# A change to a kernel

A Trainium2 kernel in raw Bass. Each change is traced through the code before it is run; then its result is given, and at the end why.

## The inputs

The reference program's inputs, by name, type and shape:

~~~text
x: float32 [8, 512, 512]
ctx_1024: float32 [8, 512, 512]
g_xattn: float32 [1]
g_ffn: float32 [1]
L0_xattn_Wq: float32 [1024, 512]
L0_xattn_bq: float32 [1024]
L0_xattn_Wk: float32 [1024, 512]
L0_xattn_bk: float32 [1024]
L0_xattn_Wv: float32 [1024, 512]
L0_xattn_bv: float32 [1024]
L0_xattn_Wo: float32 [512, 1024]
L0_ffn_w1: float32 [2048, 512]
L0_ffn_conv_w: float32 [2048, 1, 3]
L0_ffn_conv_b: float32 [2048]
L0_ffn_w2: float32 [512, 2048]
~~~

## The kernel

This version passes the check below. Parts that the changes do not touch are left out, as marked.

~~~python
from contextlib import ExitStack
import concourse.bass as bass
from concourse import mybir
P = 128
ALU = mybir.AluOpType
ACT = mybir.ActivationFunctionType
F32 = mybir.dt.float32
F32R = mybir.dt.float32r
BF16 = mybir.dt.bfloat16
AX_X = mybir.AxisListType.X
NB, S, D = 8, 512, 512
H, DK = 16, 64
HD = H * DK
F = 2048
DC = D // P
TC = S // P
NP = H // 2
FC = F // P
UP_AHEAD = 6
WP = 4
LN_EPS = 1e-5
QUANT_EPS = 1e-5
ROUND = 1.5 * 2.0**23
STAGES = 3
UNITS = 2 * H
TASKS = []
for _p in range(NP):
    TASKS.append((4 * _p, 1, "K", (_p + 1) % NP, (_p + 1) // NP))
    TASKS.append((4 * _p + 2, 1, "Q", (_p + 1) % NP, (_p + 1) // NP))
    TASKS.append((4 * _p + 3, 1, "V", (_p + 2) % NP, (_p + 2) // NP))
TASKS += [(27, 0, "X", 0, 1), (28, 0, "X", 1, 1), (29, 0, "X", 2, 1), (29, 1, "X", 3, 1)]
SPLIT_CTX = {24: (0, 1), 25: (2,), 26: (3,)}
TASKS.sort(key=lambda t: t[:2])
FIRST_TASKS = [t for t in TASKS if t[4] == 1]
NFIRST, NTASKS = len(FIRST_TASKS), len(TASKS)
class Batch:
    def __init__(self, b, first=False, last=False, two_ahead=True):
        self.b, self.first, self.last, self.two_ahead = b, first, last, two_ahead
    def upto(self, per_batch, n):
        return self.b * per_batch + n
def wait(eng, sem, value):
    if isinstance(value, int) and value <= 0:
        return
    eng.wait_ge(sem, value)
def wait_apart(eng, sem, value):
    eng.wait_ge(sem, value)
    eng.nop(nofuse=True)
def over_batches(eng, body):
    body(Batch(0, first=True))
    with eng.Fori(1, NB - 1) as b:
        body(Batch(b))
    body(Batch(NB - 1, last=True))
def attention_pass(nc, x, ctx_t, wq_t, wk_t, wv_t, bq, bk, bv, ident_dram, context_dram):
    with ExitStack() as stack:
        def sb(name, shape, dt):
            return stack.enter_context(nc.sbuf_tensor(name, shape, dt))
        def sem(name):
            return stack.enter_context(nc.semaphore(name))
        scores = stack.enter_context(nc.psum_tensor("scores", [P, 2, 2, S], F32))
        turned = stack.enter_context(nc.psum_tensor("turned", [P, 2, TC, P], F32))
        proj = stack.enter_context(nc.psum_tensor("proj", [P, S], F32))
        out_acc = stack.enter_context(nc.psum_tensor("out_acc", [P, S], F32))
        weights = {}
        for name in ("v", "k", "q"):
            weights[name] = (sb(f"w{name}H", [P, DC, HD], F32R), sb(f"w{name}L", [P, DC, HD], F32R))
        xnH, xnL = sb("xnH", [P, DC, S], F32R), sb("xnL", [P, DC, S], F32R)
        ctH, ctL = sb("ctH", [P, DC, S], F32R), sb("ctL", [P, DC, S], F32R)
        x_sb = sb("x_sb", [P, TC, D], F32)
        ct_raw = sb("ct_raw", [P, 2, S], F32)
        qHL = sb("qHL", [P, 2, 2, S], F32R)
        kHH = sb("kHH", [P, 2, 2, S], F32R)
        kL = sb("kL", [P, 2, S], F32R)
        vHL = sb("vHL", [P, 2, TC, 4, 2, DK], F32R)
        probs = sb("probs", [P, 2, 2, S], F32)
        ptH, ptL = sb("ptH", [P, TC, S], F32R), sb("ptL", [P, TC, S], F32R)
        low_rows = sb("low_rows", [DK, S], F32)
        context = sb("context", [P, 2, S], F32)
        ident = sb("ident_sb", [P, P], F32)
        bq_sb, bk_sb, bq8 = sb("bq_sb", [P, NP], F32), sb("bk_sb", [P, NP], F32), sb("bq8", [P, NP], F32)
        bv_sb = sb("bv_sb", [DK, H], F32)
        stats, mean_var = sb("stats", [P, TC, 6], F32), sb("mean_var", [P, TC, 2], F32)
        var_eps, rstd, minus_half = sb("var_eps", [P, TC], F32), sb("rstd", [P, TC], F32), sb("minus_half", [P, TC], F32)
        neg_max, row_sum, inv_sum = sb("neg_max", [P, 2, 2], F32), sb("row_sum", [P, 2, 2], F32), sb("inv_sum", [P, 2, 2], F32)
        consts_in = sem("consts_in")
        half_set, bias_scaled = sem("half_set"), sem("bias_scaled")
        stage_in = [sem(f"stage_in{i}") for i in range(STAGES)]
        weight_high, weight_low = sem("weight_high"), sem("weight_low")
        x_in = sem("x_in")
        ct_in = [sem("ct_in0"), sem("ct_in1")]
        ct_high, ct_low = sem("ct_high"), sem("ct_low")
        stats_done, var_done, rstd_done, xn_done = sem("stats_done"), sem("var_done"), sem("rstd_done"), sem("xn_done")
        mean_done = sem("mean_done")
        task_done, task_high, task_low = sem("task_done"), sem("task_high"), sem("task_low")
        k_copied = [sem("k_copied0"), sem("k_copied1")]
        scores_done, max_done, exp_done = sem("scores_done"), sem("max_done"), sem("exp_done")
        inv_done, probs_done = sem("inv_done"), sem("probs_done")
        turned_done, pt_high, pt_low = sem("turned_done"), sem("pt_high"), sem("pt_low")
        pv_done, low_rows_done, context_done = sem("pv_done"), sem("low_rows_done"), sem("context_done")
        stored = [sem("stored0"), sem("stored1")]
        def stage(i):
            i %= STAGES
            return (probs[:, i] if i < 2 else context[:]).rearrange("p a s -> p (a s)")
        order = [(w, c) for w in ("v", "k", "q") for c in range(DC)]
        arrived = {"v": DC, "k": 2 * DC, "q": 3 * DC}
        w_dram = {"q": wq_t, "k": wk_t, "v": wv_t}
        w_scale = {"q": float(DK) ** -0.5, "k": 1.0, "v": 1.0}
        def scores_first(u):
            return u % 4 == 2
        def max_first(u):
            return u % 4 == 1
        def task_count(bt, n):
            return bt.upto(NTASKS, NFIRST + n + 1)
        def tasks_of(bt, u, part):
            return [(n, t[2], t[3], t[4]) for n, t in enumerate(TASKS)
                    if t[0] == u and t[1] == part and not (bt.last and t[4])]
        def done_tasks(bt, kind, which):
            for n, t in enumerate(TASKS):
                if t[2:4] == (kind, which):
                    if t[4] == 0:
                        return task_count(bt, n)
                    if bt.first:
                        return FIRST_TASKS.index(t) + 1
                    return bt.upto(NTASKS, NFIRST + n + 1 - NTASKS)
        def pt_tile(pt, u, q):
            t = 2 * (u % 2) + q
            return pt[:, :, t * P:(t + 1) * P]
        def v_part(which, part):
            t = 2 * (which % 2)
            return vHL[:, which // 2 % 2, t:t + 2, :, part, :]
        def free_v(eng, bt, which, ahead):
            if bt is not None:
                wait(eng, pv_done, bt.upto(H, ahead * H + 4 * (which // 2) - 4))
        def free_pair(eng, bt, which, ahead):
            if bt is not None:
                wait(eng, scores_done, bt.upto(UNITS, ahead * UNITS + 4 * (which - 1)))
        block = stack.enter_context(nc.Block())
        @block.sync
        def _(sp):
            sp.dma_start(x_sb[:], x[0].rearrange("(t p) d -> p t d", p=P)).then_inc(x_in, 16)
            sp.dma_start(ident[:], ident_dram).then_inc(consts_in, 16)
            sp.dma_start(bq_sb[:], bq).then_inc(consts_in, 16)
            sp.dma_start(bk_sb[:], bk).then_inc(consts_in, 16)
            sp.dma_start(bv_sb[:], bv).then_inc(consts_in, 16)
            for i, (w, c) in enumerate(order):
                wait(sp, weight_low, i + 1 - STAGES)
                sp.dma_start(stage(i), w_dram[w][c * P:(c + 1) * P, :]).then_inc(stage_in[i % STAGES], 16)
                if i < 2:
                    sp.dma_start(ct_raw[:, i], ctx_t[0, i * P:(i + 1) * P, :]).then_inc(ct_in[i], 16)
            for c in (2, 3):
                wait(sp, ct_low, c - 1)
                sp.dma_start(ct_raw[:, c % 2], ctx_t[0, c * P:(c + 1) * P, :]).then_inc(ct_in[c % 2], 16)
            def copy_k(bt, count, pair, ahead):
                sp.wait_ge(task_high, count)
                a = pair % 2
                sp.dma_start(kHH[64:128, a, 0].bitcast(F32), kHH[0:64, a, 0].bitcast(F32)).then_inc(k_copied[a], 16)
                sp.dma_start(kHH[0:64, a, 1].bitcast(F32), kHH[64:128, a, 1].bitcast(F32)).then_inc(k_copied[a], 16)
            copy_k(None, [t[2] for t in FIRST_TASKS].index("K") + 1, 0, 0)
            def body(bt):
                for u in range(UNITS):
                    if not bt.last:
                        if u == 2:
                            sp.wait_ge(task_done, done_tasks(bt, "X", TC - 1))
                            sp.dma_start(x_sb[:], x[bt.b + 1].rearrange("(t p) d -> p t d", p=P)).then_inc(x_in, 16)
                        if u in (4, 5):
                            sp.wait_ge(ct_low, bt.upto(DC, u - 1))
                            sp.dma_start(ct_raw[:, u % 2], ctx_t[bt.b + 1, (u - 4) * P:(u - 3) * P, :]).then_inc(ct_in[u % 2], 16)
                        if u == 25:
                            for c in (2, 3):
                                sp.wait_ge(ct_low, bt.upto(DC, DC + c - 1))
                                sp.dma_start(ct_raw[:, c % 2], ctx_t[bt.b + 1, c * P:(c + 1) * P, :]).then_inc(ct_in[c % 2], 16)
                    for n, kind, which, ahead in tasks_of(bt, u, 0) + tasks_of(bt, u, 1):
                        if kind == "K":
                            copy_k(bt, task_count(bt, n), which, ahead)
                    if u % 4 == 1 and not (bt.first and u == 1):
                        store(bt, u // 4 - 1)
                if bt.last:
                    store(bt, NP - 1)
            def store(bt, pair):
                sp.wait_ge(context_done, bt.upto(H, 2 * pair + 2))
                row = bt.b * NP + pair
                sp.dma_start(context_dram[row], context[:, pair % 2]).then_inc(stored[pair % 2], 16)
# ... lines 182 to 185 left out
        def _(pool):
            pool.memset(minus_half[:], -0.5).then_inc(half_set, 1)
            pool.wait_ge(half_set, 1)
            def inverse_deviation(n):
                pool.wait_ge(var_done, n + 1)
                pool.tensor_tensor(rstd[:], var_eps[:], minus_half[:], ALU.pow).then_inc(rstd_done, 1)
            def context_low(base, c):
                pool.wait_ge(ct_high, base + c + 1)
                pool.tensor_tensor(ctL[:, c], ct_raw[:, c % 2], ctH[:, c].bitcast(F32), ALU.subtract).then_inc(ct_low, 1)
            def normalise(bt, u):
                for q in range(2):
                    if q == 0:
                        wait_apart(pool, inv_done, bt.upto(UNITS, u + 1))
                    tile = probs[:, u % 2, q]
                    pool.tensor_scalar(tile, tile, inv_sum[:, u % 2, q:q + 1], 1.0, ALU.mult, ALU.mult).then_inc(probs_done, 1)
            inverse_deviation(0)
            for c in range(DC):
                context_low(0, c)
            def body(bt):
                for u in range(UNITS):
                    normalise(bt, u)
                    if not bt.last:
                        if u == 14:
                            inverse_deviation(bt.b + 1)
                        for c in SPLIT_CTX.get(u, ()):
                            context_low(bt.b * DC + DC, c)
            over_batches(pool, body)
        @block.scalar
        def _(act):
            def copy_scaled(out, in_, scale):
                return act.activation(out, in_, ACT.Copy, scale=scale)
            def context_high(base, c, count):
                act.wait_ge(ct_in[c % 2], base * 8 + 16 * (c // 2 + 1))
                if count is not None:
                    act.wait_ge(task_done, count)
                act.copy(ctH[:, c], ct_raw[:, c % 2]).then_inc(ct_high, 1)
            def high_part(bt, count, kind, which, ahead):
                act.wait_ge(task_done, count)
                if kind == "X":
                    dst = xnH[:, :, which * P:(which + 1) * P]
                    act.copy(dst, proj[:].rearrange("p (c q) -> p c q", c=DC)).then_inc(task_high, 1)
                elif kind == "V":
                    free_v(act, bt, which, ahead)
                    act.copy(v_part(which, 0), proj[:].rearrange("p (t h d) -> p t h d", t=2, h=4)).then_inc(task_high, 1)
                else:
                    free_pair(act, bt, which, ahead)
                    dst, bias = (qHL, bq8) if kind == "Q" else (kHH, bk_sb)
                    a = which % 2
                    act.activation(dst[0:64, a, 0], proj[0:64], ACT.Identity, bias=bias[0:64, which:which + 1])
                    act.activation(dst[64:128, a, 1], proj[64:128], ACT.Identity, bias=bias[64:128, which:which + 1]).then_inc(task_high, 1)
            act.wait_ge(consts_in, 64)
            act.mul(bq8[:], bq_sb[:], w_scale["q"]).then_inc(bias_scaled, 1)
            for c in (0, 1):
                context_high(0, c, None)
            for i, (w, c) in enumerate(order):
                act.wait_ge(stage_in[i % STAGES], 16 * (i // STAGES + 1))
                copy_scaled(weights[w][0][:, c], stage(i), w_scale[w]).then_inc(weight_high, 1)
            for c in (2, 3):
                context_high(0, c, None)
            act.wait_ge(bias_scaled, 1)
            for n, t in enumerate(FIRST_TASKS):
                high_part(None, n + 1, t[2], t[3], 0)
            def exponentials(bt, u):
                act.wait_ge(max_done, bt.upto(UNITS, u + 1))
                wait(act, turned_done, bt.upto(2 * UNITS, 2 * u - 2))
                wait(act, inv_done, bt.upto(UNITS, u - 1))
                for q in range(2):
                    act.activation(probs[:, u % 2, q], scores[:, u % 2, q], ACT.Exp, bias=neg_max[:, u % 2, q:q + 1],
                                   accum_out=row_sum[:, u % 2, q:q + 1]).then_inc(exp_done, 1)
            def turned_high(bt, u):
                for q in range(2):
                    act.wait_ge(turned_done, bt.upto(2 * UNITS, 2 * u + q + 1))
                    if u % 2 == 0 and q == 0:
                        wait(act, pv_done, bt.upto(H, u // 2))
                    act.copy(pt_tile(ptH, u, q), turned[:, q]).then_inc(pt_high, 1)
            def upper_rows(bt, h):
                act.wait_ge(pv_done, bt.upto(H, h + 1))
                wait(act, context_done, bt.upto(H, h))
                act.copy(low_rows[:], out_acc[64:128]).then_inc(low_rows_done, 1)
            exponentials(Batch(0), 0)
            def body(bt):
                for u in range(UNITS):
                    if u % 2 == 1 and not (bt.first and u == 1):
                        upper_rows(bt, u // 2 - 1)
                    for n, kind, which, ahead in tasks_of(bt, u, 0):
                        high_part(bt, task_count(bt, n), kind, which, ahead)
                    if not (bt.first and u == 0):
                        turned_high(bt, u - 1)
                    for n, kind, which, ahead in tasks_of(bt, u, 1):
                        high_part(bt, task_count(bt, n), kind, which, ahead)
                    if not (bt.last and u == UNITS - 1):
                        exponentials(bt, u + 1)
                    if u in SPLIT_CTX and not bt.last:
                        last_reader = next(n for n, t in enumerate(TASKS) if t[2:] == ("K", NP - 1, 0))
                        for c in SPLIT_CTX[u]:
                            context_high(bt.b * DC + DC, c, task_count(bt, last_reader))
                if bt.last:
                    turned_high(bt, UNITS - 1)
# ... lines 284 to 286 left out
        def _(dve):
            def layer_norm_stats(n):
                dve.wait_ge(x_in, n * 16 + 16)
                for t in range(TC):
                    ins = dve.bn_stats(stats[:, t], x_sb[:, t])
                ins.then_inc(stats_done, 1)
                wait_apart(dve, stats_done, n + 1)
                for t in range(TC):
                    ins = dve.bn_aggr(mean_var[:, t], stats[:, t])
                ins.then_inc(mean_done, 1)
                dve.wait_ge(mean_done, n + 1)
                dve.tensor_scalar(var_eps[:], mean_var[:, :, 1], LN_EPS, None, ALU.add).then_inc(var_done, 1)
            def layer_norm(n):
                dve.wait_ge(rstd_done, n + 1)
                for t in range(TC):
                    dve.tensor_scalar(x_sb[:, t], x_sb[:, t], mean_var[:, t, 0:1], rstd[:, t:t + 1],
                                      ALU.subtract, ALU.mult).then_inc(xn_done, 1)
            def low_part(bt, count, kind, which, ahead):
                dve.wait_ge(task_high, count)
                if kind == "X":
                    cols = slice(which * P, (which + 1) * P)
                    dve.tensor_tensor(xnL[:, :, cols], proj[:].rearrange("p (c q) -> p c q", c=DC), xnH[:, :, cols].bitcast(F32),
                                      ALU.subtract).then_inc(task_low, 1)
                elif kind == "V":
                    for t in range(2):
                        src = proj[:, t * 4 * DK:(t + 1) * 4 * DK].rearrange("p (h d) -> p h d", h=4)
                        ins = dve.tensor_tensor(v_part(which, 1)[:, t], src, v_part(which, 0)[:, t].bitcast(F32), ALU.subtract)
                    ins.then_inc(task_low, 1)
                else:
                    a, p = which % 2, slice(which, which + 1)
                    lo, hi = slice(0, 64), slice(64, 128)
                    src, bias = (qHL, bq8) if kind == "Q" else (kHH, bk_sb)
                    dst = (qHL[hi, a, 0], qHL[lo, a, 1]) if kind == "Q" else (kL[lo, a], kL[hi, a])
                    for head, rows in ((0, lo), (1, hi)):
                        ins = dve.scalar_tensor_tensor(dst[head], proj[rows], bias[rows, p], src[rows, a, head].bitcast(F32),
                                                       ALU.add, ALU.subtract)
                    ins.then_inc(task_low, 1)
            layer_norm_stats(0)
            for i, (w, c) in enumerate(order):
                dve.wait_ge(weight_high, i + 1)
                dve.scalar_tensor_tensor(weights[w][1][:, c], stage(i), w_scale[w],
                                         weights[w][0][:, c].bitcast(F32), ALU.mult, ALU.subtract).then_inc(weight_low, 1)
                if i == 0:
                    layer_norm(0)
            for n, t in enumerate(FIRST_TASKS):
                low_part(None, n + 1, t[2], t[3], 0)
            def row_max(bt, u):
                dve.wait_ge(scores_done, bt.upto(UNITS, u + 1))
                wait(dve, exp_done, bt.upto(2 * UNITS, 2 * u - 2))
                dve.tensor_reduce(neg_max[:, u % 2], scores[:, u % 2], AX_X, ALU.max, negate=True).then_inc(max_done, 1)
            def inverse_sum(bt, u):
                dve.wait_ge(exp_done, bt.upto(2 * UNITS, 2 * u + 2))
                wait(dve, probs_done, bt.upto(2 * UNITS, 2 * u - 2))
                dve.reciprocal(inv_sum[:, u % 2], row_sum[:, u % 2]).then_inc(inv_done, 1)
            def turned_low(bt, u):
                for q in range(2):
                    dve.wait_ge(pt_high, bt.upto(2 * UNITS, 2 * u + q + 1))
                    dve.tensor_tensor(pt_tile(ptL, u, q), turned[:, q], pt_tile(ptH, u, q).bitcast(F32), ALU.subtract).then_inc(pt_low, 1)
            def add_context(bt, h):
                dve.wait_ge(low_rows_done, bt.upto(H, h + 1))
                if h % 2 == 0:
                    wait(dve, stored[h // 2 % 2], bt.upto(16 * NP // 2, 16 * (h // 4)))
                rows = slice(64 * (h % 2), 64 * (h % 2) + 64)
                dve.scalar_tensor_tensor(context[rows, h // 2 % 2], out_acc[0:64], bv_sb[:, h % H:h % H + 1], low_rows[:],
                                         ALU.add, ALU.add).then_inc(context_done, 1)
            row_max(Batch(0), 0)
            def body(bt):
                for u in range(UNITS):
                    inverse_sum(bt, u)
                    for n, kind, which, ahead in tasks_of(bt, u, 0):
                        low_part(bt, task_count(bt, n), kind, which, ahead)
                    if max_first(u):
                        row_max(bt, u + 1)
                    if not (bt.first and u == 0):
                        turned_low(bt, u - 1)
                    if not max_first(u) and not (bt.last and u == UNITS - 1):
                        row_max(bt, u + 1)
                    for n, kind, which, ahead in tasks_of(bt, u, 1):
                        low_part(bt, task_count(bt, n), kind, which, ahead)
                    if u % 2 == 1 and not (bt.first and u == 1):
                        add_context(bt, u // 2 - 1)
                    if not bt.last and u == 10:
                        layer_norm_stats(bt.b + 1)
                    if not bt.last and u == 16:
                        layer_norm(bt.b + 1)
                if bt.last:
                    turned_low(bt, UNITS - 1)
                    add_context(bt, H - 1)
            over_batches(dve, body)
        @block.tensor
        def _(pe):
            def terms(high_low_a, high_low_b):
                (aH, aL), (bH, bL) = high_low_a, high_low_b
                return (aH, bH), (aL, bH), (aH, bL)
            def project(bt, count, kind, which, ahead, half=None):
                if half != 1:
                    wait(pe, task_high, count - 1)
                    wait(pe, task_low, count - 1)
                if kind == "X":
                    pe.wait_ge(xn_done, which + 1 if bt is None else bt.upto(TC, TC + which + 1))
                    for c in range(DC):
                        mm = pe.transpose(proj[:, c * P:(c + 1) * P], x_sb[:, which, c * P:(c + 1) * P], ident[:])
                elif kind == "V":
                    if ahead or bt is None:
                        pe.wait_ge(ct_low, DC if bt is None else bt.upto(DC, 2 * DC))
                    v = which // 2
                    for i in range(2):
                        t = 2 * (which % 2) + i
                        out = proj[:, i * 4 * DK:(i + 1) * 4 * DK]
                        n = 0
                        for c in range(DC):
                            for a, b in terms((ctH, ctL), weights["v"]):
                                mm = pe.matmul(out, a[:, c, t * P:(t + 1) * P], b[:, c, v * 4 * DK:(v + 1) * 4 * DK],
                                               start=(n == 0), stop=(n == 3 * DC - 1))
                                n += 1
                else:
                    chunks = range(DC) if half is None else range(half * DC // 2, (half + 1) * DC // 2)
                    n = 3 * chunks[0]
                    for c in chunks:
                        for a, b in terms(weights[kind.lower()], (xnH, xnL) if kind == "Q" else (ctH, ctL)):
                            mm = pe.matmul(proj[:], a[:, c, which * P:(which + 1) * P], b[:, c], start=(n == 0), stop=(n == 3 * DC - 1))
                            n += 1
                if half != 0:
                    mm.then_inc(task_done, 1)
            pe.wait_ge(consts_in, 64)
            for n, t in enumerate(FIRST_TASKS):
                if t[2] in "VKQ":
                    pe.wait_ge(weight_low, arrived[t[2].lower()])
                project(None, n + 1, t[2], t[3], 0)
            def score(bt, u):
                h = u // 2
                head, a = h % 2, h // 2 % 2
                wait(pe, exp_done, bt.upto(2 * UNITS, 2 * u - 2))
                if u % 4 == 0:
                    pe.wait_ge(task_low, task_upto(bt, "Q", h // 2))
                    pe.wait_ge(k_copied[a], bt.upto(32 * NP // 2, 32 * (h // 4 + 1)))
                rows = slice(64 * head, 64 * head + 64)
                for q in range(2):
                    cols = slice((2 * (u % 2) + q) * P, (2 * (u % 2) + q + 1) * P)
                    out = scores[:, u % 2, q]
                    pe.matmul(out, qHL[:, a, head, cols], kHH[:, a, head], start=True, stop=False)
                    mm = pe.matmul(out, qHL[rows, a, head, cols], kL[rows, a], start=False, stop=True)
                mm.then_inc(scores_done, 1)
            def task_upto(bt, kind, which):
                n = next(n for n, t in enumerate(TASKS) if t[2:4] == (kind, which % NP))
                return task_count(bt, n) if which == NP else done_tasks(bt, kind, which)
            def turn(bt, u):
                for q in range(2):
                    pe.wait_ge(probs_done, bt.upto(2 * UNITS, 2 * u + q + 1))
                    wait(pe, pt_high, bt.upto(2 * UNITS, 2 * u + q - 1))
                    wait(pe, pt_low, bt.upto(2 * UNITS, 2 * u + q - 1))
                    for c in range(TC):
                        mm = pe.transpose(turned[:, q, c], probs[:, u % 2, q, c * P:(c + 1) * P], ident[:])
                    mm.then_inc(turned_done, 1)
            def weigh(bt, h):
                pe.wait_ge(pt_high, bt.upto(2 * UNITS, 4 * h + 4))
                pe.wait_ge(pt_low, bt.upto(2 * UNITS, 4 * h + 4))
                if h % 4 == 0:
                    pe.wait_ge(task_low, done_tasks(bt, "V", 2 * (h // 4) + 1))
                wait(pe, context_done, bt.upto(H, h))
                for c in range(TC):
                    v = vHL[:, h // 4 % 2, c, h % 4].rearrange("p a d -> p (a d)")
                    pe.matmul(out_acc[:], v, ptH[:, c], start=(c == 0), stop=False)
                    mm = pe.matmul(out_acc[:], v, ptL[:, c], start=False, stop=(c == TC - 1))
                mm.then_inc(pv_done, 1)
            score(Batch(0, first=True), 0)
            def body(bt):
                for u in range(UNITS):
                    if u % 2 == 1 and not (bt.first and u == 1):
                        weigh(bt, u // 2 - 1)
                    if scores_first(u):
                        score(bt, u + 1)
                        for n, kind, which, ahead in tasks_of(bt, u, 1):
                            project(bt, task_count(bt, n), kind, which, ahead, 0)
                    if not (bt.first and u == 0):
                        turn(bt, u - 1)
                    for n, kind, which, ahead in tasks_of(bt, u, 0):
                        project(bt, task_count(bt, n), kind, which, ahead)
                    if not scores_first(u) and not (bt.last and u == UNITS - 1):
                        score(bt, u + 1)
                    for n, kind, which, ahead in tasks_of(bt, u, 1):
# ... lines 468 to 472 left out
def mlp_pass(nc, x, context_dram, wo_t, w1_t, w2_t, conv_w, conv_b, g_xattn, g_ffn, ident_dram, ident16_dram, out):
    with ExitStack() as stack:
        def sb(name, shape, dt):
            return stack.enter_context(nc.sbuf_tensor(name, shape, dt))
        def sem(name):
            return stack.enter_context(nc.semaphore(name))
        down_acc = stack.enter_context(nc.psum_tensor("down_acc", [P, TC, D], F32))
        wo_acc = stack.enter_context(nc.psum_tensor("wo_acc", [P, D], F32))
        up_acc = stack.enter_context(nc.psum_tensor("up_acc", [P, 2, S], F32))
        misc = stack.enter_context(nc.psum_tensor("misc", [P, S], F32))
# ... lines 483 to 497 left out
        ident, ident16, ones = sb("ident_m", [P, P], F32), sb("ident16_m", [P, P], BF16), sb("ones", [P, P], F32)
# ... lines 499 to 525 left out
        WO_AFTER = {UP_AHEAD + t + 1: t for t in range(1, TC)}
        ADD_AFTER = {UP_AHEAD + 1 + t: t for t in range(TC)}
        QUANTISE_AFTER = {UP_AHEAD + 2 + t: t for t in range(TC)}
        TURN_AFTER = {UP_AHEAD + 3 + t: t for t in range(TC)}
        SPLIT_AFTER = {11: (0, 1), 12: (2, 3), 13: (4, 5)}
        SPLIT_LAST = (6, 7)
        OUT_AT = FC - TC
# ... lines 533 to 535 left out
        def over_batches2(eng, body):
            body(Batch(0, first=True), 0)
            with eng.Fori(0, (NB - 4) // 2) as two:
                body(Batch(two * 2 + 1), 1)
                body(Batch(two * 2 + 2), 0)
            body(Batch(NB - 3), 1)
            body(Batch(NB - 2, two_ahead=False), 0)
            body(Batch(NB - 1, last=True, two_ahead=False), 1)
        @block.sync
        def _(sp):
            def load_context(n, c):
                wait(sp, c_low, n * NP + c - 1)
                sp.dma_start(c_raw[:, c % 2], context_dram[n * NP + c]).then_inc(c_in[c % 2], 16)
            def load_x(n, par, t):
                rows = x[n].rearrange("(t p) d -> t p d", p=P)
                sp.dma_start(x1[:, par, t], rows[t]).then_inc(x_in[t], 16)
            w1_stage = stage.rearrange("p (c f) -> p c f", c=DC)
            w2_stage = stage.rearrange("p (c d) -> p c d", c=FC)
            sp.dma_start(gates[:, 0:1], g_xattn).then_inc(consts_in, 16)
            sp.dma_start(gates[:, 1:2], g_ffn).then_inc(consts_in, 16)
            for c in range(WP):
                sp.dma_start(w1_stage[:, c], w1_t[c * P:(c + 1) * P, :]).then_inc(w_in[c], 16)
            sp.dma_start(ident[:], ident_dram).then_inc(consts_in, 16)
            sp.dma_start(ident16[:], ident16_dram).then_inc(consts_in, 16)
            sp.dma_start(taps[:], conv_w).then_inc(consts_in, 16)
# ... lines 561 to 576 left out
            def body(bt, par):
                if bt.two_ahead:
                    for c in range(NP):
                        load_context(bt.b + 2, c)
                for t in range(TC):
                    sp.wait_ge(out_done, bt.upto(TC, t + 1))
                    rows = out[bt.b].rearrange("(t p) d -> t p d", p=P)
                    sp.dma_start(rows[t], act_out[:, OUT_AT + t]).then_inc(stored[t], 16)
                    if bt.two_ahead:
                        load_x(bt.b + 2, par, t)
# ... lines 587 to 595 left out
            def context_low(n, c):
                pool.wait_ge(c_high, n * NP + c + 1)
                pool.tensor_tensor(cL[:, c], c_raw[:, c % 2], cH[:, c].bitcast(F32), ALU.subtract).then_inc(c_low, 1)
            def inverse_deviation(n, t):
                pool.wait_ge(var_done, n * TC + t + 1)
                pool.tensor_tensor(rstd[:, t:t + 1], var_eps[:, t:t + 1], minus_half[:, t:t + 1], ALU.pow).then_inc(rstd_done, 1)
# ... lines 602 to 607 left out
            def add_left_tap(n, f):
                pool.wait_ge(products_done, n * FC + f + 1)
                pool.tensor_tensor(conv[:, f % 2], conv[:, f % 2], left_tap[:, f % 2], ALU.add).then_inc(left_added, 1)
# ... lines 611 to 633 left out
        def _(act):
            def magnitudes(i, c, junk):
                act.wait_ge(w_in[c], 16 * (i + 1))
                piece = slice(c * D * F // P // WP, (c + 1) * D * F // P // WP)
                junk = junk[:].rearrange("p c s -> p (c s)")
                act.activation(junk[:, piece], stage[:, piece], ACT.Abs, accum_out=abs_sum[:, i, c:c + 1]).then_inc(w_summed, 1)
# ... lines 640 to 643 left out
            act.wait_ge(wo_in, 16)
            act.copy(woH[:], wo_stage).then_inc(wo_high, 1)
            def context_high(n, c, count):
                act.wait_ge(c_in[c % 2], 64 * n + 16 * (c // 2 + 1))
                wait(act, wo_done, count)
                act.copy(cH[:, c], c_raw[:, c % 2]).then_inc(c_high, 1)
            def copy_xqT(n, par, t):
                act.wait_ge(xqT_turned, n * TC + t + 1)
                cols = misc[:].bitcast(BF16)[:, 0:D].rearrange("p (c q) -> p c q", c=DC)
                act.copy(xqT[:, par, :, t * P:(t + 1) * P], cols).then_inc(xqT_done, 1)
            def copy_up_scale(n):
                act.wait_ge(up_spread, n + 1)
                wait(act, hidden_done, n * FC)
                act.copy(up_scale[:], misc[:]).then_inc(up_scale_done, 1)
            for c in range(NP):
                context_high(0, c, 0)
# ... lines 660 to 667 left out
            def tap_products(n, f):
                act.wait_ge(hidden_done, n * FC + f + 1)
                act.activation(left_tap[:, f % 2], hidden[:, f % 2, 0:S], ACT.Copy, scale=taps[:, f, 0:1])
                wait(act, act_done, n * FC + f - 1)
                act.activation(conv[:, f % 2], hidden[:, f % 2, 1:S + 1], ACT.Identity, bias=conv_bias[:, f:f + 1],
                               scale=taps[:, f, 1:2]).then_inc(products_done, 1)
            def silu(n, f, first=False):
                act.wait_ge(conv_done, n * FC + f + 1)
                if first:
                    if f == 0:
                        act.wait_ge(w_free, 2)
                elif f < UP_AHEAD:
                    act.wait_ge(act_q_done, n * FC - FC + f + 1)
                elif f == UP_AHEAD:
                    act.wait_ge(act_q_done, n * FC)
                if f >= OUT_AT:
                    wait(act, stored[f - OUT_AT], n * 16)
                act.activation(act_out[:, f], conv[:, f % 2], ACT.Silu).then_inc(act_done, 1)
# ... lines 686 to 689 left out
            def body(bt, par):
# ... lines 691 to 711 left out
                wait(act, scaled_odd, bt.upto(FC // 2, 0))
                act.copy(down_quant[:], misc[:]).then_inc(down_quant_done, 1)
                if not bt.last:
                    for f in range(2, UP_AHEAD):
# ... lines 716 to 719 left out
        def _(dve):
            class Chain:
                def __init__(self, before):
                    self.before, self.n = before, 0
                def then(self, ins, apart=False):
                    self.n += 1
                    ins.then_inc(dve_step, 1)
                    (wait_apart if apart else wait)(dve, dve_step, self.before + self.n)
            def add_attention(chain, n, par, t):
                dve.wait_ge(wo_done, n * TC + t + 1)
                dve.wait_ge(x_in[t], (n + 1) * 16)
                dve.scalar_tensor_tensor(x1[:, par, t], wo_acc[:] if t == 0 else down_acc[:, t], tanh_gates[:, 0:1], x1[:, par, t], ALU.mult, ALU.add).then_inc(x1_done, 1)
                dve.wait_ge(x1_done, n * TC + t + 1)
                chain.then(dve.bn_stats(stats[:, t], x1[:, par, t]), apart=True)
                chain.then(dve.bn_aggr(mean_var[:, t], stats[:, t]))
                dve.tensor_scalar(var_eps[:, t:t + 1], mean_var[:, t, 1:2], LN_EPS, None, ALU.add).then_inc(var_done, 1)
            def quantise_tile(chain, n, par, t):
                dve.wait_ge(rstd_done, n * TC + t + 1)
# ... lines 738 to 744 left out
                wait(dve, xqT_turned, n * TC + t + 1 - TC)
                dve.tensor_scalar(xq[:, t], tile, ROUND, None, ALU.subtract).then_inc(xq_done, 1)
                if t == 0:
                    wait(dve, up_scale_done, n)
                ins = dve.tensor_scalar(up_diag_sb[:, t], ident[:], up_gain[:, col], None, ALU.mult)
                if t == TC - 1:
                    ins.then_inc(up_diag, 1)
            head = Chain(0)
            def quantise_weight(i, wq):
                dve.wait_ge(w_total, i + 1)
                head.then(dve.tensor_reduce(abs_total[:, i:i + 1], down_acc[:, 0, i * WP:(i + 1) * WP], AX_X, ALU.add))
                head.then(dve.tensor_scalar(w_mean[:, i:i + 1], abs_total[:, i:i + 1], 1.0 / (D * F), QUANT_EPS, ALU.mult, ALU.max))
                head.then(dve.reciprocal(w_inv[:, i:i + 1], w_mean[:, i:i + 1]))
                head.then(dve.tensor_scalar(stage, stage, w_inv[:, i:i + 1], ROUND, ALU.mult, ALU.add))
                wq = wq[:].rearrange("p c s -> p (c s)")
                dve.tensor_scalar(wq, stage, ROUND, 1.0, ALU.subtract, ALU.min).then_inc(w_free, 1)
                dve.wait_ge(w_free, i + 1)
                dve.tensor_scalar(wq, wq, -1.0, None, ALU.max).then_inc(w_ready, 1)
            quantise_weight(0, w1q)
            dve.wait_ge(consts_in, 96)
# ... lines 765 to 773 left out
            HEAD = head.n
            OWN, AHEAD = 6, 7 * TC
            def scale_hidden(n, f):
                dve.wait_ge(up_done, n * FC + f + 1)
                if f == 0:
                    dve.wait_ge(up_scale_done, n + 1)
                wait(dve, conv_done, n * FC + f - 1)
                dve.tensor_tensor(hidden[:, f % 2, 1:S + 1], up_acc[:, f % 2], up_scale[:], ALU.mult).then_inc(hidden_done, 1)
            def add_right_tap(n, f):
                dve.wait_ge(left_added, n * FC + f + 1)
                dve.scalar_tensor_tensor(conv[:, f % 2], hidden[:, f % 2, 2:S + 2], taps[:, f, 2:3], conv[:, f % 2],
                                         ALU.mult, ALU.add).then_inc(conv_done, 1)
# ... lines 786 to 789 left out
            def largest(slot, begin, end):
                return dve.tensor_reduce(act_max[:, slot], act_out[:, begin:end].rearrange("p f s -> p s f"), AX_X, ALU.max,
                                         apply_absolute_value=True)
            def body(bt, par):
# ... lines 794 to 821 left out
                for t in range(TC):
                    ins = dve.tensor_scalar(down_diag_sb[:, t], ident[:], down_inv[:, t:t + 1], None, ALU.mult)
                ins.then_inc(down_diag, 1)
                dve.tensor_scalar(out_gain[:], down_step[:], down_gain[:], None, ALU.mult)
                if not bt.last:
# ... lines 827 to 846 left out
        def _(pe):
            def wo_tile(n, t):
# ... lines 849 to 855 left out
                for c in range(NP):
                    for a, b in ((cH, woH), (cL, woH), (cH, woL)):
                        mm = pe.matmul(acc, a[:, c, t * P:(t + 1) * P], b[:, c], start=(i == 0), stop=(i == 3 * NP - 1))
                        i += 1
                mm.then_inc(wo_done, 1)
            def turn_xq(n, t):
                pe.wait_ge(xq_done, n * TC + t + 1)
                if t > 0:
                    pe.wait_ge(xqT_done, n * TC + t)
                else:
                    wait(pe, down_quant_done, n - 1)
                out = misc[:].bitcast(BF16)
                for c in range(DC):
                    mm = pe.transpose(out[:, c * P:(c + 1) * P], xq[:, t, c * P:(c + 1) * P], ident16[:])
                mm.then_inc(xqT_turned, 1)
            def spread_up_scale(n):
                pe.wait_ge(up_diag, n + 1)
                pe.wait_ge(xqT_done, n * TC + TC)
                pe.matmul(misc[:], ones[:], up_diag_sb[:].rearrange("p t k -> p (t k)"), start=True, stop=True).then_inc(up_spread, 1)
            def total_magnitude(i):
                pe.wait_ge(w_summed, (i + 1) * WP)
                pe.matmul(down_acc[:, 0, i * WP:(i + 1) * WP], ones[:], abs_sum[:, i], start=True, stop=True).then_inc(w_total, 1)
# ... lines 878 to 888 left out
            def up(n, par, f):
                wait(pe, hidden_done, n * FC + f - 1)
                for c in range(DC):
                    mm = pe.matmul(up_acc[:, f % 2], w1q[:, c, f * P:(f + 1) * P], xqT[:, par, c], start=(c == 0), stop=(c == DC - 1))
                mm.then_inc(up_done, 1)
            pe.wait_ge(w_ready, 1)
            for f in range(UP_AHEAD):
# ... lines 896 to 900 left out
            def down(bt, f):
                pe.wait_ge(act_q_done, bt.upto(FC, f + 1))
                if f == 0:
                    wait(pe, out_done, bt.upto(TC, 0))
                    if not bt.last:
                        pe.wait_ge(x1_done, bt.upto(TC, 2 * TC))
                for t in range(TC):
                    mm = pe.matmul(down_acc[:, t], act_q[:, f, t * P:(t + 1) * P], w2q[:, f], start=(f == 0), stop=(f == FC - 1))
                if f == FC - 1:
                    mm.then_inc(down_done, 1)
            def body(bt, par):
                for f in range(UP_AHEAD, FC):
# ... lines 913 to 924 left out
                for t in range(TC):
                    mm = pe.transpose(misc[:, t * P:(t + 1) * P], act_max[:, 0, t * P:(t + 1) * P], ident[:])
                mm.then_inc(max_turned, 1)
                if not bt.last:
                    up(bt.b + 1, 1 - par, 2)
# ... lines 930 to 940 left out
def gated_cross_attention_block(nc, x, ctx_t, wq_t, wk_t, wv_t, bq, bk, bv, wo_t, w1_t, w2_t, conv_w, conv_b,
                                g_xattn, g_ffn, ident, ident16, out):
    context_dram = nc.dram_tensor("context_dram", [NB * NP, P, S], F32).ap()
    attention_pass(nc, x, ctx_t, wq_t, wk_t, wv_t, bq, bk, bv, ident, context_dram)
    mlp_pass(nc, x, context_dram, wo_t, w1_t, w2_t, conv_w, conv_b, g_xattn, g_ffn, ident, ident16, out)
def kernel(x, ctx_1024, g_xattn, g_ffn, L0_xattn_Wq, L0_xattn_bq, L0_xattn_Wk, L0_xattn_bk, L0_xattn_Wv, L0_xattn_bv,
# ... lines 947 to 951 left out
    def turned(a, *axes):
        return np.ascontiguousarray(np.transpose(np.asarray(a), axes or None))
# ... lines 954 to 968 left out
    args = {name: nc.dram_tensor(f"in_{name}", a.shape, mybir.dt.from_np(a.dtype), kind="ExternalInput").ap()
            for name, a in arrays.items()}
    out = nc.dram_tensor("out_x", (NB, S, D), F32, kind="ExternalOutput").ap()
# ... lines 972 to 975 left out
~~~

## The check

Each version is built for the chip and then run in the instruction-level simulator with its race detector on. The run must end, and the outputs must be finite and agree with the reference within bounds. A version can fail by a data race, a semaphore race, a deadlock, NaN or inf, wrong values, a read of memory that it has not written, or a refusal by the build. The simulator fills memory that was never written with NaN and refuses most reads of bytes that still belong to an earlier tile.

## Change 1, to the kernel above

~~~diff
--- before.py
+++ after.py
@@ -33,6 +33,8 @@
 TASKS.sort(key=lambda t: t[:2])
 FIRST_TASKS = [t for t in TASKS if t[4] == 1]
 NFIRST, NTASKS = len(FIRST_TASKS), len(TASKS)
+assert [t[2:4] for t in FIRST_TASKS] == [("X", 0), ("V", 0), ("X", 1), ("K", 0), ("X", 2), ("X", 3), ("Q", 0), ("V", 1)]
+FIRST_AFTER = {3: (0,), 5: (1,), 7: (2,), 9: (3,), 10: (4,), 11: (5, 6, 7)}
 class Batch:
     def __init__(self, b, first=False, last=False, two_ahead=True):
         self.b, self.first, self.last, self.two_ahead = b, first, last, two_ahead
@@ -108,6 +110,8 @@
             return u % 4 == 2
         def max_first(u):
             return u % 4 == 1
+        def bank(bt, count):
+            return out_acc if bt is None and count % 2 == 0 else proj
         def task_count(bt, n):
             return bt.upto(NTASKS, NFIRST + n + 1)
         def tasks_of(bt, u, part):
@@ -144,11 +148,9 @@
             for i, (w, c) in enumerate(order):
                 wait(sp, weight_low, i + 1 - STAGES)
                 sp.dma_start(stage(i), w_dram[w][c * P:(c + 1) * P, :]).then_inc(stage_in[i % STAGES], 16)
-                if i < 2:
-                    sp.dma_start(ct_raw[:, i], ctx_t[0, i * P:(i + 1) * P, :]).then_inc(ct_in[i], 16)
-            for c in (2, 3):
-                wait(sp, ct_low, c - 1)
-                sp.dma_start(ct_raw[:, c % 2], ctx_t[0, c * P:(c + 1) * P, :]).then_inc(ct_in[c % 2], 16)
+                if i < DC:
+                    wait(sp, ct_low, i - 1)
+                    sp.dma_start(ct_raw[:, i % 2], ctx_t[0, i * P:(i + 1) * P, :]).then_inc(ct_in[i % 2], 16)
             def copy_k(bt, count, pair, ahead):
                 sp.wait_ge(task_high, count)
                 a = pair % 2
@@ -221,18 +223,19 @@
                 act.copy(ctH[:, c], ct_raw[:, c % 2]).then_inc(ct_high, 1)
             def high_part(bt, count, kind, which, ahead):
                 act.wait_ge(task_done, count)
+                acc = bank(bt, count)
                 if kind == "X":
                     dst = xnH[:, :, which * P:(which + 1) * P]
-                    act.copy(dst, proj[:].rearrange("p (c q) -> p c q", c=DC)).then_inc(task_high, 1)
+                    act.copy(dst, acc[:].rearrange("p (c q) -> p c q", c=DC)).then_inc(task_high, 1)
                 elif kind == "V":
                     free_v(act, bt, which, ahead)
-                    act.copy(v_part(which, 0), proj[:].rearrange("p (t h d) -> p t h d", t=2, h=4)).then_inc(task_high, 1)
+                    act.copy(v_part(which, 0), acc[:].rearrange("p (t h d) -> p t h d", t=2, h=4)).then_inc(task_high, 1)
                 else:
                     free_pair(act, bt, which, ahead)
                     dst, bias = (qHL, bq8) if kind == "Q" else (kHH, bk_sb)
                     a = which % 2
-                    act.activation(dst[0:64, a, 0], proj[0:64], ACT.Identity, bias=bias[0:64, which:which + 1])
-                    act.activation(dst[64:128, a, 1], proj[64:128], ACT.Identity, bias=bias[64:128, which:which + 1]).then_inc(task_high, 1)
+                    act.activation(dst[0:64, a, 0], acc[0:64], ACT.Identity, bias=bias[0:64, which:which + 1])
+                    act.activation(dst[64:128, a, 1], acc[64:128], ACT.Identity, bias=bias[64:128, which:which + 1]).then_inc(task_high, 1)
             act.wait_ge(consts_in, 64)
             act.mul(bq8[:], bq_sb[:], w_scale["q"]).then_inc(bias_scaled, 1)
             for c in (0, 1):
@@ -240,11 +243,12 @@
             for i, (w, c) in enumerate(order):
                 act.wait_ge(stage_in[i % STAGES], 16 * (i // STAGES + 1))
                 copy_scaled(weights[w][0][:, c], stage(i), w_scale[w]).then_inc(weight_high, 1)
-            for c in (2, 3):
-                context_high(0, c, None)
-            act.wait_ge(bias_scaled, 1)
-            for n, t in enumerate(FIRST_TASKS):
-                high_part(None, n + 1, t[2], t[3], 0)
+                if i in (1, 2):
+                    context_high(0, i + 1, None)
+                if i == 4:
+                    act.wait_ge(bias_scaled, 1)
+                for n in FIRST_AFTER.get(i, ()):
+                    high_part(None, n + 1, *FIRST_TASKS[n][2:4], 0)
             def exponentials(bt, u):
                 act.wait_ge(max_done, bt.upto(UNITS, u + 1))
                 wait(act, turned_done, bt.upto(2 * UNITS, 2 * u - 2))
@@ -303,13 +307,14 @@
                                       ALU.subtract, ALU.mult).then_inc(xn_done, 1)
             def low_part(bt, count, kind, which, ahead):
                 dve.wait_ge(task_high, count)
+                acc = bank(bt, count)
                 if kind == "X":
                     cols = slice(which * P, (which + 1) * P)
-                    dve.tensor_tensor(xnL[:, :, cols], proj[:].rearrange("p (c q) -> p c q", c=DC), xnH[:, :, cols].bitcast(F32),
+                    dve.tensor_tensor(xnL[:, :, cols], acc[:].rearrange("p (c q) -> p c q", c=DC), xnH[:, :, cols].bitcast(F32),
                                       ALU.subtract).then_inc(task_low, 1)
                 elif kind == "V":
                     for t in range(2):
-                        src = proj[:, t * 4 * DK:(t + 1) * 4 * DK].rearrange("p (h d) -> p h d", h=4)
+                        src = acc[:, t * 4 * DK:(t + 1) * 4 * DK].rearrange("p (h d) -> p h d", h=4)
                         ins = dve.tensor_tensor(v_part(which, 1)[:, t], src, v_part(which, 0)[:, t].bitcast(F32), ALU.subtract)
                     ins.then_inc(task_low, 1)
                 else:
@@ -318,7 +323,7 @@
                     src, bias = (qHL, bq8) if kind == "Q" else (kHH, bk_sb)
                     dst = (qHL[hi, a, 0], qHL[lo, a, 1]) if kind == "Q" else (kL[lo, a], kL[hi, a])
                     for head, rows in ((0, lo), (1, hi)):
-                        ins = dve.scalar_tensor_tensor(dst[head], proj[rows], bias[rows, p], src[rows, a, head].bitcast(F32),
+                        ins = dve.scalar_tensor_tensor(dst[head], acc[rows], bias[rows, p], src[rows, a, head].bitcast(F32),
                                                        ALU.add, ALU.subtract)
                     ins.then_inc(task_low, 1)
             layer_norm_stats(0)
@@ -328,8 +333,8 @@
                                          weights[w][0][:, c].bitcast(F32), ALU.mult, ALU.subtract).then_inc(weight_low, 1)
                 if i == 0:
                     layer_norm(0)
-            for n, t in enumerate(FIRST_TASKS):
-                low_part(None, n + 1, t[2], t[3], 0)
+                for n in FIRST_AFTER.get(i, ()):
+                    low_part(None, n + 1, *FIRST_TASKS[n][2:4], 0)
             def row_max(bt, u):
                 dve.wait_ge(scores_done, bt.upto(UNITS, u + 1))
                 wait(dve, exp_done, bt.upto(2 * UNITS, 2 * u - 2))
@@ -379,20 +384,21 @@
                 (aH, aL), (bH, bL) = high_low_a, high_low_b
                 return (aH, bH), (aL, bH), (aH, bL)
             def project(bt, count, kind, which, ahead, half=None):
+                acc = bank(bt, count)
                 if half != 1:
-                    wait(pe, task_high, count - 1)
-                    wait(pe, task_low, count - 1)
+                    wait(pe, task_high, count - (2 if bt is None else 1))
+                    wait(pe, task_low, count - (2 if bt is None else 1))
                 if kind == "X":
                     pe.wait_ge(xn_done, which + 1 if bt is None else bt.upto(TC, TC + which + 1))
                     for c in range(DC):
-                        mm = pe.transpose(proj[:, c * P:(c + 1) * P], x_sb[:, which, c * P:(c + 1) * P], ident[:])
+                        mm = pe.transpose(acc[:, c * P:(c + 1) * P], x_sb[:, which, c * P:(c + 1) * P], ident[:])
                 elif kind == "V":
                     if ahead or bt is None:
                         pe.wait_ge(ct_low, DC if bt is None else bt.upto(DC, 2 * DC))
                     v = which // 2
                     for i in range(2):
                         t = 2 * (which % 2) + i
-                        out = proj[:, i * 4 * DK:(i + 1) * 4 * DK]
+                        out = acc[:, i * 4 * DK:(i + 1) * 4 * DK]
                         n = 0
                         for c in range(DC):
                             for a, b in terms((ctH, ctL), weights["v"]):
@@ -404,7 +410,7 @@
                     n = 3 * chunks[0]
                     for c in chunks:
                         for a, b in terms(weights[kind.lower()], (xnH, xnL) if kind == "Q" else (ctH, ctL)):
-                            mm = pe.matmul(proj[:], a[:, c, which * P:(which + 1) * P], b[:, c], start=(n == 0), stop=(n == 3 * DC - 1))
+                            mm = pe.matmul(acc[:], a[:, c, which * P:(which + 1) * P], b[:, c], start=(n == 0), stop=(n == 3 * DC - 1))
                             n += 1
                 if half != 0:
                     mm.then_inc(task_done, 1)
~~~

### Trace

1. The diff, in order:
 - Constants: an assert on the `FIRST_TASKS` order, and `FIRST_AFTER`, which maps weight index i to first-task indices.
 - `bank(bt, count)`: `out_acc` for even counts when `bt is None`, else `proj`.
 - SP: the four batch-0 `ct_raw` loads all move inside the weight loop (`ct_in`, `ct_low`).
 - ACT `high_part`: reads `acc` instead of `proj`.
 - ACT start: `context_high` 2 and 3 follow i = 1 and 2; `bias_scaled` is waited on at i = 4; first tasks' high parts are interleaved by `FIRST_AFTER`.
 - DVE `low_part`: reads `acc`; first tasks' low parts are interleaved the same way.
 - PE `project`: writes `acc`; for `bt is None` the waits on `task_high` and `task_low` drop from count - 1 to count - 2.

2. The assert. Tasks with ahead 1 are K0 (28,1), Q0 (30,1), V0 (27,1) from `_p` = 6, V1 (31,1) from `_p` = 7, X0 (27,0), X1 (28,0), X2 (29,0), X3 (29,1). Sorted by (unit, part): X0, V0, X1, K0, X2, X3, Q0, V1. The assert holds. Counts are X0=1, V0=2, X1=3, K0=4, X2=5, X3=6, Q0=7, V1=8. `FIRST_AFTER` lists indices 0 to 7, each once and in order, so semaphore counts keep their meaning.

3. Banks. `scores` is 2*2*512 fp32, four banks; `turned` is 2*4*128 fp32, two; `proj` and `out_acc` take one each: eight in all. Odd counts use `proj`, even ones `out_acc`, so neighbouring tasks touch different banks. Task count overwrites the bank of count - 2, and `wait(pe, task_high, count - 2)` with the same on `task_low` covers both readers. V0 in `out_acc` may run while ACT reads X0 in `proj`: different banks, no collision. Within one task, DVE reads only after `dve.wait_ge(task_high, count)`. Closed as far as PSUM reuse goes.

4. Handover to the main loop. Does `weigh(0)` write `out_acc` while V1 (count 8) is still being read? It runs at u = 3 and has `pe.wait_ge(task_low, done_tasks(bt, "V", 1))`, which is `FIRST_TASKS.index(t) + 1` = 8. DVE raises that after its last read, and ACT's read comes before it. The first loop task has count 9 or more, a `bt`, bank `proj`, and waits for 8 and 8. With a symbolic count, `bt is None and ...` stops early. Closed.

5. SP loads. i = 0, 1: `wait(sp, ct_low, i - 1)` has a value at or below 0 and is skipped. i = 2 waits for `ct_low` 1, then reloads slot 0; i = 3 waits for 2, then slot 1. ACT after i = 1 waits for `ct_in[0]` at 32; SP needs `ct_low` 1, which pool gives after `ct_high` 1 and `rstd_done`, and those need only `var_done` and the first `ct` load. After i = 2 ACT waits for `ct_in[1]` at 32; SP at i = 3 first needs `weight_low` 1, which DVE gives from weight 0 without any later ACT work. No cycle. The second DMA on each `ct_in` follows ACT's wait on the first through `ct_high` and `ct_low`, so the counts do not mix.

6. Deadlock over the interleaving.
 - i = 3: ACT needs `task_done` 1; X0 needs `xn_done` 1, from DVE after weight 0.
 - i = 5: V0 needs `weight_low` 4 and `ct_low` 4; DVE passes i = 3 once X0 is high.
 - i = 7: X1 needs `task_low` 1 only, and V0 before it on PE.
 - i = 9: K0 needs `weight_low` 8, given by DVE at i = 7 before its low part of X1, and `task_low` 2 from i = 5.
 - i = 10: X2 needs 3 and 3.
 - i = 11: X3 needs 4 and 4; Q0 needs `weight_low` 12, which DVE raises before its three low parts.
 SP at i = 11 needs `weight_low` 9, available from DVE at i = 8. All waits can be met.

7. Biases. ACT waits for `consts_in` 64 before the loop; K0 at i = 9 and Q0 at i = 11 come after `bias_scaled` at i = 4. DVE reads biases after `task_high`. Closed.

8. The shortened wait also guarded SBUF operands, not only PSUM. Does each first task still wait for what it reads? V0 and V1 read `ctH`, `ctL` (wait `ct_low` 4) and `wv` (`weight_low` 4). K0 reads the same context and `wk` (`weight_low` 8). X tasks read `x_sb` after `xn_done`. Those are covered independently.

9. Q0, count 7, multiplies `b[:, c]` from `(xnH, xnL)`, each operand all 512 columns. Columns 384:512 are written by X3, count 6: ACT's `act.copy(dst, acc...)` to `xnH` and DVE's `tensor_tensor(xnL[:, :, cols], ...)`. PE now waits for `task_high` 5 and `task_low` 5, which cover X0, X1 and X2 only. Before the change, the values were 6 and 6 and did cover X3.

10. Could another wait order X3 for Q0? `pe.wait_ge(weight_low, arrived["q"])` is `weight_low` 12. DVE raises it with the weight instruction at i = 11, and only afterwards runs `low_part(None, 6, ...)` for X3 from `FIRST_AFTER[11] = (5, 6, 7)`. ACT likewise raises `weight_high` 12 before its high part of X3. So 12 says nothing about X3's two results. PE's own X3 transposes precede Q0, but they only fill `out_acc`; the writes to `xnH` and `xnL` come from other engines. `project` has no `xn_done` or other wait in the Q branch. Nothing orders those reads.

11. Timing of the overlap. When DVE reaches `weight_low` 12, PE is released with `task_low` at 5 (X2 done at i = 10). DVE then starts the X3 subtraction into `xnL`, while PE starts `wqH*xnH`, `wqL*xnH`, `wqH*xnL` for c = 0. The third matmul reads `xnL[:, 0]` with columns 384:512 possibly being written or still unwritten. ACT's copy into `xnH` has probably landed by then, since it can run beside DVE's last weight instruction, but it is unordered as well. The Trainium skill's overview says that engines run in parallel and synchronise only through semaphores, so no implicit order helps.

12. Remaining places. `copy_k` waits for `task_high` 4, unchanged in value. `score` for u = 0 waits for Q0's `task_low` 7 and `k_copied`. The staging space in `probs` and `context` is reused only after row maxima, which follow all first tasks on DVE. These close.

13. Weighing. Banks, deadlock order and semaphore counts hold. The fault is Q0 reading `xnH` and `xnL` columns of X3 with waits that stop at count 5. The missing order exists on every schedule, so the race detector should name it. On an unlucky schedule the same read would meet unwritten NaN bytes, but that is a consequence and ranks below. The forecast is a data race between PE's Q0 matmuls and the X3 writes by DVE or ACT.

Verdict before the run: it fails with a data race (chance of passing: 4 in 100).

### Result

The version failed with a data race.

~~~text
RaceCondition: Single-core race (core 0)
READ(xnH) without proper synchronization with prior op WRITE(xnH) which is Activation instruction #24, but this READ is only synchronized with Activation instructions through #23.
Prior Instruction I-897 : ACT TensorCopy wait:S[task_done]>=6 out=[dt.float32r@xnH_set+384:[[2048, 128], [512, 4], [1, 128]]] in=[dt.float32@out_acc_set:[[512, 128], [1, 512]]]  update:S[task_high]++1
Current Instruction I-4314 :  PE Matmult wait:S[task_low]>=5 out=[dt.float32@proj_set:[[512, 128], [1, 512]]] in=[dt.float32r@xnH_set:[[2048, 128], [1, 512]], dt.float32r@wqH_set:[[4096, 128], [1, 128]]] start_tensor_calc=True stop_tensor_calc=False tile_size=(128, 128) tile_position=(0, 0) 
~~~

## Trying a fix

Step 9 found it: I-897, Activation #24, is X3's `xnH` copy at offset 384, raising `task_high` to 6; I-4314 is Q0's first matmul, held only at `task_low` 5. Q0 needs both counts at 6; no other first task reads `xnH` or `xnL`.

~~~diff
--- before.py
+++ after.py
@@ -387,6 +387,7 @@
                 acc = bank(bt, count)
                 if half != 1:
-                    wait(pe, task_high, count - (2 if bt is None else 1))
-                    wait(pe, task_low, count - (2 if bt is None else 1))
+                    behind = 2 if bt is None and kind != "Q" else 1
+                    wait(pe, task_high, count - behind)
+                    wait(pe, task_low, count - behind)
                 if kind == "X":
                     pe.wait_ge(xn_done, which + 1 if bt is None else bt.upto(TC, TC + which + 1))
~~~

Q0, count 7, now waits for 6 on both semaphores, so X3's `xnH` and `xnL` writes precede its matmuls. X3 waits only for count 4, and its two parts need nothing from Q0, so no cycle arises. Other first tasks keep the two-bank overlap. The remaining risk is a fault behind this one, in the interleaved loads or the handover to `score` and `weigh`; their waits appear to close. Chance of passing: 91 in 100.

The patched version passed the check.

The pass confirms that Q0 behind count 6 is ordered after X3's writes; the patched version was not run on a chip. It cures the fault and gives up only Q0's overlap with X3's high and low parts. Two words are too narrow: "held only at `task_low` 5" omits `task_high` 5 and `weight_low` 12, and "X3 waits only for count 4" omits `xn_done` 4. A third is too wide: "no other first task reads `xnH` or `xnL`" holds of the reads in `project` alone, since the low parts of the X tasks also read `xnH`, each behind its own `task_high` count.

## Why change 1 failed

The deciding rule, from the Trainium skill's overview, is that engines run in parallel and synchronise only through semaphores. Before the change, the count - 1 waits in `project` protected Q0's operands `xnH` and `xnL` as well as the single PSUM bank. A second bank replaces the bank's part of that order, but not the operands' part. A chip could therefore read stale or unwritten columns; the version was not run on one.

The trace in hindsight. The forecast of a data race was right. Steps 9 and 10 decided it, and both hold. The message names the `xnH` pair; the `xnL` pair of steps 9 and 11 was just as unordered by the code, and the `task_low` wait of the patched version covers it.

Three steps have false words, none of which bears on the verdict. Step 1 says that the four `ct_raw` loads all move inside the weight loop, but the first two were there already. Step 5 says that `ct_high` 1 and `rstd_done` need only `var_done` and the first `ct` load, but ACT also passes `act.wait_ge(consts_in, 64)` before its first `context_high`. Step 6 says that X1 needs `task_low` 1 only, but X1 also waits for `task_high` 1 and `xn_done` 2. The pass of the patched version bears out, for the simulator, the closings of steps 3 to 7 and 12.

To carry over. When a wait is loosened, list every access that its old count also ordered, and check that each read or write of what the dropped tasks write, and each write to what they read, is still ordered in some other way.
